# A change to a kernel

A Trainium2 kernel in raw Bass. Each change is traced through the code before it is run; then its result is given, and at the end why.

## The inputs

From the reference program:

~~~python
kernel_name = 'mk_hybrid_d1_jaxref_r8_5ee010'
~~~

The reference program's inputs, by name, type and shape:

~~~text
L0_attn_a_tokens: float32 [8, 256, 128]
L0_attn_a_Wq: float32 [128, 256]
L0_attn_a_Wkv: float32 [128, 1280]
L0_attn_a_Wout: float32 [1024, 128]
L0_attn_b_W: float32 [32, 128]
L0_attn_b_b: float32 [32]
L0_ffn_gate_w: float32 [32, 128]
L0_ffn_expert_gate: float32 [32, 64, 128]
L0_ffn_expert_up: float32 [32, 64, 128]
L0_ffn_expert_down: float32 [32, 128, 64]
L0_ffn_shared_gate_w: float32 [64, 128]
L0_ffn_shared_up_w: float32 [64, 128]
L0_ffn_shared_down_w: float32 [128, 64]
~~~

## The kernel

This version passes the check below. Parts that the changes do not touch are left out, as marked.

~~~python
from contextlib import ExitStack
import numpy as np
import concourse.bass as bass
from concourse import mybir
F32 = mybir.dt.float32
F32R = mybir.dt.float32r
I32 = mybir.dt.int32
ALU = mybir.AluOpType
ACT = mybir.ActivationFunctionType
AX = mybir.AxisListType
P = 128
B, L, D = 8, 256, 128
T = B * L
NT = T // P
# ... lines 15 to 17 left out
NG = H // HG
NS = B * NG
E, I, TOPK, NGRP, TOPG = 32, 64, 8, 8, 4
EPG = E // NGRP
K = 32
CT = 4
CH = CT * P
NC = T // CH
NU = 2 * NC
NE = E // 2
NP = NE + 1
LAG = 4
RING = 5
# ... lines 31 to 48 left out
W2, W0, W1 = 5, 6, 7
G0, D0, MB = 1, 5, 0
# ... lines 51 to 56 left out
class Turns:
    def __init__(self):
        self.at = {}
        self.count = {MB: 0, W2: 0, W0: 0, W1: 0}
    def add(self, bank, *job):
        self.count[bank] += 1
        self.at[job] = (bank, self.count[bank])
def attention_turns(turns):
# ... lines 65 to 80 left out
    for k, job in enumerate(order):
        turns.add((W0, W1, W2)[k % 3], *job)
# ... lines 83 to 85 left out
    for k, job in enumerate(order):
        turns.add((W0, W1)[k % 2], *job)
def expert_turns(turns):
    for u in range(NU + 1):
        if u + 1 < NU:
            turns.add(MB, "px", u + 1)
            turns.add(MB, "pl", u + 1)
        if u:
            turns.add(MB, "fo", u - 1)
        if 2 <= u < NC + 2:
            turns.add(W1, "mx", u - 2)
            turns.add(W1, "ml", u - 2)
            turns.add(W1, "mb", u - 2)
            turns.add(MB, "mu", u - 2)
            turns.add(W1, "mo", u - 2)
        if u + 1 < NU:
            turns.add(MB, "pc", u + 1)
def up_banks():
    at, last = {}, {}
    for u in range(NU):
        for p in range(NE):
            bank = (UB[p % 2] if u == 0 else UB[((u - 1) * NE + p) % 3])
            at[u, p] = bank, last.get(bank)
            last[bank] = u * NP + p
    return at
def after(engine, semaphore, count):
    if count <= 0:
        return
    engine.wait_ge(semaphore, count)
def hybrid_layer(nc, x_in, wa_in, wo_in, wb_in, bb_in, gw_in, wf_in, sd_in, band, wdram, out):
    turns = Turns()
    attention_turns(turns)
    expert_turns(turns)
    up_bank = up_banks()
    with ExitStack() as ctx:
        def sb(name, shape, dt=F32):
            return ctx.enter_context(nc.sbuf_tensor(name, shape, dt))
        X = sb("X", [P, NT * D])
        ident = sb("ident", [P, P])
# ... lines 125 to 131 left out
        wout = sb("wout", [P, H * DV // P, D])
# ... lines 133 to 146 left out
        x32 = sb("x32", [P, CH])
        fxh0 = sb("fxh0", [P, CH], F32R)
        fxl0 = sb("fxl0", [P, CH], F32R)
# ... lines 150 to 163 left out
        wTs = sb("wTs", [E, CH])
        PS = ctx.enter_context(nc.psum_tensor("PS", [P, 8, 512], F32))
        Z = Sems(ctx, nc, "full0 full5 full6 full7 free0 free5 free6 free7")
        ld = Sems(ctx, nc, "in_x0 in_x in_wv0 in_wv1 in_wq in_wp in_wo in_wf0 in_wf1 in_sd in_gw in_wb in_bb zeroed")
        cs = Sems(ctx, nc, "id0 id half rid ind0 ind rm rf sel fpad zero sel1 sdz wah wal wfh wfl sdh sdl")
# ... lines 169 to 175 stand in the diff
            bank, k = turns.at[job]
            return Z(f"full{bank}"), k
        def freed(*job):
            bank, k = turns.at[job]
            return Z(f"free{bank}"), k
        def bank_of(*job):
            return turns.at[job][0]
        def free_of(*job):
            return Z(f"free{turns.at[job][0]}")
# ... lines 185 to 222 left out
        with ExitStack() as rest:
            def rb(name, shape, dt=F32):
                return rest.enter_context(nc.sbuf_tensor(name, shape, dt))
            wbc0 = rb("wbc0", [P, NE, CH])
            sil = rb("sil", [P, 2, CH])
            hb = rb("hb", [P, RING, CH])
            hh = rb("hh", [P, RING, CH], F32R)
            hl = rb("hl", [P, RING, CH], F32R)
            hhs = rb("hhs", [P, CH], F32R)
            oT = rb("oT", [P, CH])
            fxh1 = rb("fxh1", [P, CH], F32R)
            fxl1 = rb("fxl1", [P, CH], F32R)
            xm32 = rb("xm32", [P, CH])
            xnm = rb("xnm", [P, 2, CT, P])
            wbc1 = rb("wbc1", [P, NE, CH])
# ... lines 238 to 256 left out
        out_tiles = out.rearrange("(t p) d -> p t d", p=P)
        band_taps = band.rearrange("t (p q) -> p t q", q=BW + 1)
        band_rows = band[:, 0:P * BW].rearrange("t (p q) -> p t q", q=BW)
        def Xt(tile, n=1):
            return X[:, tile * D:(tile + n) * D]
        def pair(u, p):
# ... lines 263 to 268 stand in the diff
            sp.dma_start(X[:, 0:2 * D].rearrange("p (t d) -> p t d", d=D), x_tiles[:, 0:2, :]).then_inc(ld("in_x0"), 16)
            for name, cols in FIRST_WEIGHTS:
                sp.dma_start(wa[:, cols], wa_in[:, cols]).then_inc(ld(name), 16)
            sp.dma_start(X[:, 2 * D:NT * D].rearrange("p (t d) -> p t d", d=D), x_tiles[:, 2:NT, :]).then_inc(ld("in_x"), 16)
            sp.dma_start(wout[:, :, :], wo_in.rearrange("(k p) d -> p k d", p=P)).then_inc(ld("in_wo"), 16)
            sp.dma_start(gw[:, :], gw_in).then_inc(ld("in_gw"), 16)
            sp.dma_start(wb[:, :], wb_in).then_inc(ld("in_wb"), 16)
            sp.dma_start(bb[:, :], bb_in.partition_broadcast(P)).then_inc(ld("in_bb"), 16)
            for m in range(2):
                sp.dma_start(sdr[m * I:(m + 1) * I, :], sd_in).then_inc(ld("in_sd"), 16)
            def weight_piece(k):
                after(sp, cs("wfl"), k - 1)
                sp.dma_start(wfs[:, k % 2, :], wf_in[:, k * PC:(k + 1) * PC]).then_inc(ld(f"in_wf{k % 2}"), 16)
            weight_piece(0)
            weight_piece(1)
            sp.wait_ge(cs("zero"), 1)
            for t in range(NT):
                sp.dma_start(band_rows[:, t, :], zero[:, :]).then_inc(ld("zeroed"), 16)
            for k in range(2, PIECES):
                weight_piece(k)
            def spread_weights(u):
                sp.wait_ge(*freed("pc", u))
                for k in range(len(PARTS) - 1):
                    after(sp, F(f"bc{k}"), 32 * (u - 1))
                sp.dma_start(wdram[u % 2, :, :], wTs[:, :]).then_inc(F("wput"), 16)
                sp.wait_ge(F("wput"), 16 * (u + 1))
                after(sp, F("h"), pair(u - 1, 0))
                if u == 0:
                    sp.wait_ge(*full("g", B - 1, NQ - 1))
                    sp.wait_ge(A("n2v"), 2 * B)
                if u == 1:
                    sp.wait_ge(*freed("y", B - 1, 1))
                rows = wdram[u % 2, :, :].rearrange("(s m) t -> m s t", m=2)
                for k in range(len(PARTS) - 1):
                    a, b = PARTS[k], PARTS[k + 1]
                    if u == 0 and b == NE:
                        sp.wait_ge(cs("wfl"), PIECES)
                    for m in range(2):
                        sp.dma_start(wbc[u % 2][m * I:(m + 1) * I, a:b, :],
                                     rows[m, a:b, :].partition_broadcast(I)).then_inc(F(f"bc{k}"), 16)
            def store(c):
                sp.wait_ge(*freed("fo", NC + c))
                sp.dma_start(out_tiles[:, c * CT:(c + 1) * CT, :],
                             Xt(c * CT, CT).rearrange("p (t d) -> p t d", d=D)).then_inc(fin_out, 16)
            spread_weights(0)
            for u in range(NU):
                if u > NC:
# ... lines 316 to 323 stand in the diff
            g.memset(ident[:, :], 0.0).then_inc(cs("id0"), 1)
            g.memset(half[:, 0:1], 0.5).then_inc(cs("half"), 1)
            g.memset(half[:, 1:2], -0.5).then_inc(cs("half"), 1)
            g.iota(rowid[:, :], pattern=[[0, 1]], base=0, channel_multiplier=1).then_inc(cs("rid"), 1)
            pool.wait_ge(cs("id0"), 1)
            g.affine_select(out=ident[:, :], in_=ident[:, :], compare_op=ALU.not_equal, fill=1.0, base=0,
                            pattern=[[-1, P]], channel_multiplier=1).then_inc(cs("id"), 1)
            pool.wait_ge(cs("half"), 2)
            def inverse_deviation(r):
                pool.wait_ge(A("mv"), 2 * (r + 1))
                after(pool, A("xn"), 2 * r)
                g.tensor_scalar(veA[:, :], mvA[:, :, 1], LN_EPS, None, ALU.add).then_inc(A("ve"), 1)
# ... lines 336 to 355 left out
            def output_norms(q):
                pool.wait_ge(*freed("nt", q))
# ... lines 358 to 362 left out
            def last_output_norms(it):
                q = B - 1
                pool.wait_ge(*freed("nt", q))
                signal = A("sr") if it else A("sr_half")
                g.tensor_tensor(sr[:, it, :], n2o[:, it, :], half[:, 0:1].to_broadcast([P, H]), ALU.pow).then_inc(signal, 1)
# ... lines 368 to 373 left out
            def prep_deviation(u):
                pool.wait_ge(F("p_mv"), CT * (u + 1))
                after(pool, F("p_xn"), CT * u)
                g.tensor_scalar(ve[:, :], mv[:, :, 1], LN_EPS, None, ALU.add).then_inc(F("p_ve"), 1)
# ... lines 378 to 383 left out
            def prep_low(u):
                pool.wait_ge(*freed("px", u))
                g.tensor_tensor(fxl[u % 2][:, :], x32[:, :], fxh[u % 2][:, :].bitcast(F32), ALU.subtract).then_inc(F("p_xl"), 1)
# ... lines 387 to 410 left out
            def mix_deviation(c):
                pool.wait_ge(M("m_mv"), CT * (c + 1))
                after(pool, M("m_xn"), CT * c)
                g.tensor_scalar(mve[:, :], mmv[:, :, 1], LN_EPS, None, ALU.add).then_inc(M("m_ve"), 1)
# ... lines 415 to 419 left out
                g.tensor_tensor(mshift[:, :], mnmean[:, :], mrstd[:, :], ALU.mult).then_inc(M("m_sh"), 1)
            def hidden_low(u, p):
                n = pair(u, p)
                pool.wait_ge(F("hh"), n + 1)
                after(pool, F("dn"), n - RING + 1)
# ... lines 425 to 431 stand in the diff
                    if u == 0 and p == 2:
                        last_output_norms(0)
                    if u == 0 and p == 5:
                        last_output_norms(1)
                    if u == 0 and p == 6:
                        last_output_scales()
                    if p == (3 if u else 4) and u + 1 < NU:
                        prep_low(u + 1)
                    if p == 12 and 1 <= u <= NC:
                        mix_deviation(u - 1)
                    if p == 14 and u + 2 < NU:
                        prep_deviation(u + 2)
        @block.scalar
        def _(act):
            s = nc.scalar
            def first_weights_high(k):
                name, cols = FIRST_WEIGHTS[k]
                act.wait_ge(ld(name), 16)
                s.activation(wah[:, cols], wa[:, cols], ACT.Copy).then_inc(cs("wah"), 1)
            first_weights_high(0)
            first_weights_high(1)
            def tokens_high(n):
                act.wait_ge(*full("xT", n))
                if n:
                    act.wait_ge(*full("g", n - 1, NQ - 1))
                s.activation(xTh[:, :], PS[:, bank_of("xT", n), 0:L], ACT.Copy).then_inc(A("xTh"), 1)
            def keep_values(n, t, k):
                act.wait_ge(*full("v", n, t, k))
                after(act, A("av"), NG * (n - 1))
                s.activation(v[:, n % 2, t, k * 512:(k + 1) * 512], PS[:, bank_of("v", n, t, k), :],
                             ACT.Copy).then_inc(free_of("v", n, t, k), 1)
            def square_values(n, t):
                act.wait_ge(*freed("v", n, t, 0))
                act.wait_ge(*freed("v", n, t, 1))
                after(act, A("n2v"), 2 * n + t)
                s.activation(sqv[:, :], v[:, n % 2, t, :], ACT.Square).then_inc(A("sqv"), 1)
            def square_pairs(n, t):
                act.wait_ge(*full("qk", n, t))
                after(act, A("n2q"), 2 * (n - 1) + t + 1)
                s.activation(sqqk[:, t, :], PS[:, bank_of("qk", n, t), :], ACT.Square).then_inc(free_of("qk", n, t), 1)
            def keep_group(n, j):
                act.wait_ge(*full("g", n, j))
                after(act, A("S"), 2 * (NG * (n - 1) + (2 if j == 0 else NG)))
                s.activation(qk[:, j, :], PS[:, bank_of("g", n, j), :], ACT.Copy).then_inc(free_of("g", n, j), 1)
# ... lines 476 to 482 left out
            def keep_output(i):
                b, g = divmod(i, NG)
                act.wait_ge(A("av"), i + 1)
                if b >= 2:
                    act.wait_ge(*freed("F", b - 2, g))
                s.activation(Osb[:, b % 2, g, :], PS[:, O0, :], ACT.Copy).then_inc(A("Oc"), 1)
                if b >= 1:
                    act.wait_ge(*full("nb", b - 1))
                s.activation(sqO[:, g, :], PS[:, O0, :], ACT.Square).then_inc(A("sqO"), 1)
            def keep_norms(q):
                act.wait_ge(*full("nb", q))
                if q:
                    act.wait_ge(*full("nt", q - 1))
                s.activation(n2T[:, :], PS[:, bank_of("nb", q), 0:L], ACT.Copy).then_inc(free_of("nb", q), 1)
            def keep_factors(q):
                act.wait_ge(*full("ft", q))
                if q:
                    act.wait_ge(*full("F", q - 1, NG - 1))
                s.activation(FT[:, :], PS[:, bank_of("ft", q), 0:L], ACT.Copy).then_inc(free_of("ft", q), 1)
# ... lines 502 to 504 left out
            def weight_high(k):
                act.wait_ge(ld(f"in_wf{k % 2}"), 16 * (k // 2 + 1))
                s.activation(wfh[:, k * PC:(k + 1) * PC], wfs[:, k % 2, :], ACT.Copy).then_inc(cs("wfh"), 1)
            def prep_normalise(u, tiles=range(CT)):
                act.wait_ge(F("p_sh"), u + 1)
                if u:
                    act.wait_ge(*full("px", u - 1))
# ... lines 512 to 514 left out
            def prep_tokens(u):
                act.wait_ge(*full("px", u))
                after(act, F("p_xl"), u)
                if u:
                    act.wait_ge(*full("pl", u - 1))
                s.activation(x32[:, :], PS[:, bank_of("px", u), :], ACT.Copy).then_inc(F("p_x32"), 1)
                s.activation(fxh[u % 2][:, :], PS[:, bank_of("px", u), :], ACT.Copy).then_inc(free_of("px", u), 1)
            def prep_scores(u):
                act.wait_ge(*full("pl", u))
                s.activation(th0[:, :], PS[:, bank_of("pl", u), 0:CT * E], ACT.Tanh, scale=0.5).then_inc(free_of("pl", u), 1)
                act.wait_ge(*freed("pl", u))
                after(act, F("p_ms"), u)
                s.activation(sc[:, :], th0[:, :], ACT.Copy, bias=0.5, scale=0.5).then_inc(F("p_sc"), 1)
            def prep_weights(u):
                act.wait_ge(*full("pc", u))
                after(act, F("wput"), 16 * u)
                s.activation(wTs[:, :], PS[0:E, bank_of("pc", u), :], ACT.Copy).then_inc(free_of("pc", u), 1)
# ... lines 532 to 536 left out
            square_values(0, 0)
# ... lines 538 to 541 left out
            square_values(0, 1)
# ... lines 543 to 548 left out
            for b in range(B):
# ... lines 550 to 556 left out
                if more:
                    keep_values(n, 0, 0)
                    keep_values(n, 0, 1)
                if b:
                    keep_norms(q)
# ... lines 562 to 570 stand in the diff
                weight_high(NG * b + 1)
                if b == B - 2:
                    prep_tokens(0)
                if last:
                    prep_weights(0)
# ... lines 576 to 592 left out
                if b == 0:
                    act.wait_ge(ld("in_sd"), 32)
                    s.activation(wfh[:, WSD:WSD + P], sdr[:, :], ACT.Copy).then_inc(cs("sdh"), 1)
# ... lines 596 to 599 left out
            def gate(u, p):
                n = pair(u, p)
                act.wait_ge(F("G"), n + 1)
                rows = P if p < NE else I
                after(act, F("h"), n - 1)
                s.activation(sil[0:rows, n % 2, :], PS[0:rows, G0 + n % 2, :], ACT.Silu).then_inc(F("silu"), 1)
            def hidden_high(u, p):
                n = pair(u, p)
                act.wait_ge(F("h"), n + 1)
                if p < NE:
                    after(act, F("dn"), n - RING + 1)
                    s.activation(hh[:, n % RING, :], hb[:, n % RING, :], ACT.Copy).then_inc(F("hh"), 1)
                else:
                    after(act, F("dn"), pair(u - 1, NE) + 1)
                    s.activation(hhs[0:I, :], hb[0:I, n % RING, :], ACT.Copy).then_inc(F("hh"), 1)
            def keep_sum(u):
                act.wait_ge(F("dn"), pair(u, NE) + 1)
                if u:
                    act.wait_ge(*full("fo", u - 1))
                s.activation(oT[:, :], PS[:, D0, :], ACT.Copy).then_inc(F("oT"), 1)
            def mix_normalise(c, tiles):
                act.wait_ge(M("m_sh"), c + 1)
                if c >= 2:
                    act.wait_ge(*full("mo", c - 2))
                for t in tiles:
                    s.activation(xnm[:, c % 2, t, :], Xt(c * CT + t), ACT.Identity, bias=mshift[:, t:t + 1],
                                 scale=mrstd[:, t:t + 1]).then_inc(M("m_xn"), 1)
            def mix_put(c):
                act.wait_ge(M("m_w"), c + 1)
                act.wait_ge(ld("zeroed"), 16 * NT)
                for t in range(CT):
                    s.dma_start(band_taps[:, c * CT + t:c * CT + t + 1, 0:K], wS[:, c % 2, t:t + 1, :]).then_inc(M("m_put"), 16)
            def mix_get(c):
                act.wait_ge(M("m_put"), 16 * CT * (c + 1))
                if c:
                    act.wait_ge(*full("mu", c - 1))
                s.dma_start(band4[:, :, :], band_rows[:, c * CT:(c + 1) * CT, :]).then_inc(M("m_get"), 16)
            def mix_tokens(c):
                act.wait_ge(*full("mx", c))
                if c:
                    act.wait_ge(*full("ml", c - 1))
                s.activation(xm32[:, :], PS[:, bank_of("mx", c), :], ACT.Copy).then_inc(free_of("mx", c), 1)
# ... lines 642 to 645 left out
            def mix_band(c):
                act.wait_ge(*full("mb", c))
                if c:
                    act.wait_ge(*full("mo", c - 1))
                s.activation(bs1[:, :, :], PS[:, bank_of("mb", c), :].rearrange("p (t l) -> p t l", t=CT),
                             ACT.Copy).then_inc(free_of("mb", c), 1)
            for u in range(NU):
                first = u == 0
                for p in range(NP):
                    if p == LAG - 1 and u:
                        keep_sum(u - 1)
# ... lines 657 to 659 left out
                    elif u:
                        hidden_high(u - 1, NE)
                    if first:
                        if p == 0:
                            keep_norms(B - 1)
                        if p == 2:
# ... lines 666 to 672 stand in the diff
                    if u + 1 < NU:
                        if p in (0, 1) and not first:
                            prep_normalise(u + 1, range(p * CT // 2, (p + 1) * CT // 2))
                        if p == (3 if first else 2):
                            prep_tokens(u + 1)
                        if p == (5 if first else 4):
                            prep_scores(u + 1)
                        if p == (15 if first else 13):
                            prep_weights(u + 1)
                    if 2 <= u < NC + 2:
                        if p == 3:
# ... lines 684 to 697 stand in the diff
            dve.wait_ge(cs("rid"), 1)
            v_.tensor_scalar(rowm[:, :], rowid[:, :], HG - 1, None, ALU.bitwise_and).then_inc(cs("rm"), 1)
            dve.wait_ge(cs("rm"), 1)
            v_.tensor_copy(rowf[:, :], rowm[:, :]).then_inc(cs("rf"), 1)
            dve.wait_ge(cs("rf"), 1)
# ... lines 703 to 705 left out
            def token_stats(r):
                if r == 1:
                    dve.wait_ge(ld("in_x"), 16)
                for t in range(2):
                    v_.bn_stats(stA[:, t, :], Xt(2 * r + t)).then_inc(A("stats"), 1)
# ... lines 711 to 714 left out
            def normalise(r):
                dve.wait_ge(A("rstd"), r + 1)
                if r:
                    dve.wait_ge(*full("xT", r - 1))
                for t in range(2):
                    v_.tensor_scalar(xnA[:, t, :], Xt(2 * r + t), mvA[:, t, 0:1], rsA[:, t:t + 1],
                                     ALU.subtract, ALU.mult).then_inc(A("xn"), 1)
            def tokens_low(n):
                dve.wait_ge(A("xTh"), n + 1)
                v_.tensor_tensor(xTl[:, :], PS[:, bank_of("xT", n), 0:L], xTh[:, :].bitcast(F32),
                                 ALU.subtract).then_inc(free_of("xT", n), 1)
            def value_norms(n, t):
                dve.wait_ge(A("sqv"), 2 * n + t + 1)
                v_.tensor_reduce(n2[:, n % 3, t, 2 * H:3 * H], sqv[:, :].rearrange("p (h d) -> p h d", d=DV),
                                 AX.X, ALU.add).then_inc(A("n2v"), 1)
            def pair_norms(n, t):
                dve.wait_ge(*freed("qk", n, t))
                v_.tensor_reduce(n2[:, n % 3, t, 0:2 * H], sqqk[:, t, :].rearrange("p (h d) -> p h d", d=DK),
                                 AX.X, ALU.add).then_inc(A("n2q"), 1)
# ... lines 734 to 739 left out
            def squares(i):
                if i >= NS:
                    return
                for f in range(2):
                    dve.wait_ge(A("relu"), 2 * i + f + 1)
                    after(dve, A("av"), i - 1)
                    v_.scalar_tensor_tensor(aT[:, i % 2, 2 * f:2 * f + 2, :], PS[:, S0 + 2 * f:S0 + 2 * f + 2, :], 0.0,
                                            rl[:, f, :, :], ALU.max, ALU.mult).then_inc(A("a"), 1)
            def gather_norms(q):
                dve.wait_ge(*full("nt", q))
# ... lines 750 to 753 left out
            def output_factors(q):
# ... lines 755 to 764 left out
                if q:
                    dve.wait_ge(*full("ft", q - 1))
# ... lines 767 to 771 left out
                v_.tensor_tensor(low, by_group, high, ALU.subtract).then_inc(A("f"), 1)
            def scale_output(q, g):
                dve.wait_ge(*full("F", q, g))
                if q:
                    dve.wait_ge(*full("y", q - 1, 1))
                dve.wait_ge(A("Oc"), NG * q + g + 1)
                v_.tensor_tensor(OTs[:, g, :], Osb[:, q % 2, g, :], PS[:, bank_of("F", q, g), :],
                                 ALU.mult).then_inc(free_of("F", q, g), 1)
            def add_attention(q, it):
                dve.wait_ge(*full("y", q, it))
                v_.tensor_tensor(Xt(2 * q + it), Xt(2 * q + it), PS[:, bank_of("y", q, it), 0:P], ALU.add).then_inc(
                    free_of("y", q, it), 1)
            def weight_low(k):
                dve.wait_ge(cs("wfh"), k + 1)
                v_.tensor_tensor(wfl[:, k * PC:(k + 1) * PC], wfs[:, k % 2, :], wfh[:, k * PC:(k + 1) * PC].bitcast(F32),
                                 ALU.subtract).then_inc(cs("wfl"), 1)
            def prep_stats(u):
                if u < NC:
                    dve.wait_ge(*freed("y", 2 * u + 1, 1))
                else:
                    dve.wait_ge(*freed("mo", u - NC))
                for t in range(CT):
                    v_.bn_stats(stats[:, t, :], Xt((u % NC) * CT + t)).then_inc(F("p_stats"), 1)
# ... lines 795 to 798 left out
            def group_scores(u):
                dve.wait_ge(F("p_sc"), u + 1)
                v_.tensor_reduce(gs[:, :, 0:NGRP], sc[:, :].rearrange("p (t g e) -> p t g e", t=CT, e=EPG), AX.X,
                                 ALU.add).then_inc(F("p_gs"), 1)
# ... lines 803 to 822 left out
            def choose_experts(u):
# ... lines 824 to 826 left out
                v_.tensor_reduce(ws[:, :], m8[:, :, :], AX.X, ALU.add).then_inc(F("p_ws"), 1)
            def combine(u):
                dve.wait_ge(F("p_mr"), CT * (u + 1))
                v_.tensor_tensor(wsel[:, :, :], ms[:, :, :], mr[:, :, :], ALU.subtract).then_inc(F("p_wsel"), 1)
                dve.wait_ge(F("p_ws"), u + 1)
                v_.reciprocal(winv[:, :], ws[:, :]).then_inc(F("p_winv"), 1)
                dve.wait_ge(F("p_winv"), u + 1)
                dve.wait_ge(F("p_wsel"), u + 1)
                if u:
                    dve.wait_ge(*full("pc", u - 1))
                v_.scalar_tensor_tensor(comb[:, :, :], winv[:, :].unsqueeze(2).to_broadcast([P, CT, E]), 1e12, wsel[:, :, :],
                                        ALU.min, ALU.mult).then_inc(F("p_comb"), 1)
# ... lines 839 to 846 left out
            def first_weights_low(k):
                cols = FIRST_WEIGHTS[k][1]
                dve.wait_ge(cs("wah"), k + 1)
                v_.tensor_tensor(wal[:, cols], wa[:, cols], wah[:, cols].bitcast(F32), ALU.subtract).then_inc(cs("wal"), 1)
# ... lines 851 to 882 left out
            squares(0)
# ... lines 884 to 887 left out
            for b in range(B):
# ... lines 889 to 897 left out
                squares(NG * b + 1)
# ... lines 899 to 912 left out
                squares(NG * b + 2)
                if more:
                    value_norms(n, 0)
                    clear_norms(n, 0)
                if b == B - 4:
                    prep_stats(0)
                if more:
# ... lines 920 to 928 stand in the diff
                squares(NG * b + 4)
                if n + 1 < B:
                    tokens_low(n + 1)
                if b == 0:
                    dve.wait_ge(cs("sdh"), 1)
                    v_.tensor_tensor(wfl[0:I, WSD:WSD + P], sdr[0:I, :], wfh[0:I, WSD:WSD + P].bitcast(F32),
                                     ALU.subtract).then_inc(cs("sdl"), 1)
                if r >= 0:
                    add_attention(r, 1)
# ... lines 938 to 941 left out
            def hidden(u, p):
                n = pair(u, p)
                dve.wait_ge(F("silu"), n + 1)
                if p < NE:
                    bank = up_bank[u, p][0]
                    dve.wait_ge(F("U"), u * NE + p + 1)
                    v_.tensor_tensor(PS[:, bank, :], sil[:, n % 2, :], PS[:, bank, :], ALU.mult).then_inc(F("t"), 1)
                    dve.wait_ge(F("t"), u * NE + p + 1)
                    part = next(k for k in range(len(PARTS) - 1) if p < PARTS[k + 1])
                    dve.wait_ge(F(f"bc{part}"), 32 * (u + 1))
                    after(dve, *low_of(n - RING))
                    v_.tensor_tensor(hb[:, n % RING, :], PS[:, bank, :], wbc[u % 2][:, p, :], ALU.mult).then_inc(F("h"), 1)
                else:
                    after(dve, *low_of(n - RING))
                    v_.tensor_tensor(hb[0:I, n % RING, :], sil[0:I, n % 2, :], PS[I:P, G0 + n % 2, :],
                                     ALU.mult).then_inc(F("h"), 1)
            def shared_low(u):
                dve.wait_ge(F("hh"), pair(u, NE) + 1)
                v_.tensor_tensor(hhs[I:P, :], hb[0:I, pair(u, NE) % RING, :], hhs[0:I, :].bitcast(F32),
                                 ALU.subtract).then_inc(F("hls"), 1)
            def add_experts(u):
                c = u % NC
                dve.wait_ge(*full("fo", u))
                v_.tensor_tensor(Xt(c * CT, CT), Xt(c * CT, CT), PS[:, bank_of("fo", u), :], ALU.add).then_inc(
                    free_of("fo", u), 1)
            def mix_stats(c):
                dve.wait_ge(*freed("fo", c))
                for t in range(CT):
                    v_.bn_stats(mstats[:, t, :], Xt(c * CT + t)).then_inc(M("m_stats"), 1)
# ... lines 971 to 974 left out
            def mix_logits(c):
                dve.wait_ge(*full("ml", c))
                v_.tensor_tensor(lb[:, :, :], PS[:, bank_of("ml", c), 0:CT * K].rearrange("p (t k) -> p t k", t=CT),
                                 bb[:, :].unsqueeze(1).to_broadcast([P, CT, K]), ALU.add).then_inc(free_of("ml", c), 1)
                dve.wait_ge(*freed("ml", c))
# ... lines 980 to 982 left out
                v_.tensor_tensor(ls[:, :, :], lb[:, :, :], mx[:, :].unsqueeze(2).to_broadcast([P, CT, K]),
                                 ALU.subtract).then_inc(M("m_ls"), 1)
            def mix_weights(c):
                dve.wait_ge(M("m_e"), c + 1)
                v_.tensor_reduce(es[:, :], ee[:, :, :], AX.X, ALU.add).then_inc(M("m_es"), 1)
# ... lines 988 to 993 left out
            def mix_halo(c):
                dve.wait_ge(*full("mu", c))
                if c:
                    dve.wait_ge(*full("mo", c - 1))
                v_.tensor_copy(bs2[:, :, :], PS[0:K, bank_of("mu", c), 0:CT // 2 * P].rearrange("p (t l) -> p t l", l=P)).then_inc(
                    free_of("mu", c), 1)
            def add_mix(c):
                dve.wait_ge(*full("mo", c))
                v_.tensor_tensor(Xt(c * CT, CT), Xt(c * CT, CT), PS[:, bank_of("mo", c), :], ALU.add).then_inc(
                    free_of("mo", c), 1)
            scale_output(B - 2, 2)
            scale_output(B - 2, 3)
            for u in range(NU):
                first = u == 0
                for p in range(NP):
                    hidden(u, p)
                    if p == 0 and u:
                        shared_low(u - 1)
                    if first:
                        if p == 0:
                            prep_stats(1)
                        if p == 2:
# ... lines 1016 to 1037 stand in the diff
                    if u + 1 < NU:
                        if p == (6 if first else 5):
                            group_scores(u + 1)
                        if p == 7:
                            choose_groups(u + 1)
                        if p == (9 if first else 8):
                            mask_scores(u + 1)
                        if p == (10 if first else 9):
                            choose_experts(u + 1)
                        if p == (12 if first else 10):
                            combine(u + 1)
                    if p == 6 and u:
                        add_experts(u - 1)
                    if p == 12 and 1 <= u <= NC:
# ... lines 1052 to 1059 stand in the diff
                return nc.tensor.matmul(o, w, m, start=start, stop=stop)
            def split3(o, wh_, wl_, mh_, ml_, start=True, stop=True):
                mm(o, wh_, mh_, start, False)
                mm(o, wh_, ml_, False, False)
                return mm(o, wl_, mh_, False, stop)
            filled = {MB: 0, W2: 0, W0: 0, W1: 0}
            def turn(*job):
                bank, k = turns.at[job]
                filled[bank] += 1
                assert filled[bank] == k, (job, bank, k, filled[bank])
                after(pe, Z(f"free{bank}"), k - 1)
                return bank, Z(f"full{bank}")
            def transpose_tokens(n):
                pe.wait_ge(A("xn"), 2 * (n + 1))
                bank, done = turn("xT", n)
                for t in range(2):
                    last = nc.tensor.transpose(PS[:, bank, t * P:(t + 1) * P], xnA[:, t, :], ident[:, :])
                last.then_inc(done, 1)
# ... lines 1078 to 1080 left out
            def values(n, t, k):
                bank, done = turn("v", n, t, k)
                by_token(n, t, W_V + 512 * k, bank).then_inc(done, 1)
            def pairs(n, t):
                bank, done = turn("qk", n, t)
                by_token(n, t, W_QK, bank).then_inc(done, 1)
            def group(n, j):
                bank, done = turn("g", n, j)
# ... lines 1089 to 1092 left out
                last.then_inc(done, 1)
            def score(i):
# ... lines 1095 to 1098 left out
                pe.wait_ge(*freed("g", b, jq))
                pe.wait_ge(*freed("g", b, 1))
# ... lines 1101 to 1121 left out
            def norms(q):
                pe.wait_ge(A("sqO"), NG * (q + 1))
                bank, done = turn("nb", q)
# ... lines 1125 to 1128 left out
                last.then_inc(done, 1)
            def transpose_norms(q):
                pe.wait_ge(*freed("nb", q))
                bank, done = turn("nt", q)
                for it in range(2):
                    last = nc.tensor.transpose(PS[:, bank, it * P:(it + 1) * P], n2T[:, it * P:(it + 1) * P], ident[:, :])
                last.then_inc(done, 1)
            def transpose_factors(q):
                pe.wait_ge(A("f"), q + 1)
                bank, done = turn("ft", q)
                for it in range(2):
                    last = nc.tensor.transpose(PS[:, bank, it * P:(it + 1) * P], Fpad[:, it, :], ident[:, :])
                last.then_inc(done, 1)
            def spread_factors(q, pair_of_groups):
                pe.wait_ge(*freed("ft", q))
                groups = (2 * pair_of_groups, 2 * pair_of_groups + 1)
                turns_of = [turn("F", q, g) for g in groups]
                for s in range(2):
                    for g, (bank, done) in zip(groups, turns_of):
                        rows = slice(SLOT * g, SLOT * (g + 1))
                        last = mm(PS[:, bank, s * L:(s + 1) * L], sel[rows, s, :], FT[rows, :], True, True)
                        if s == 1:
                            last.then_inc(done, 1)
            def project(q, it):
                for g in range(NG):
                    pe.wait_ge(*freed("F", q, g))
                bank, done = turn("y", q, it)
                nk = H * DV // P
                for k in range(nk):
                    last = mm(PS[:, bank, 0:P], OTs[:, k // 2, (k % 2) * L + it * P:(k % 2) * L + (it + 1) * P], wout[:, k, :],
                              k == 0, k == nk - 1)
                last.then_inc(done, 1)
            def prep_transpose(u):
                pe.wait_ge(F("p_xn"), CT * (u + 1))
                bank, done = turn("px", u)
                for t in range(CT):
                    last = nc.tensor.transpose(PS[:, bank, t * P:(t + 1) * P], xnp[:, t, :], ident[:, :])
                last.then_inc(done, 1)
            def prep_logits(u):
                pe.wait_ge(F("p_x32"), u + 1)
                bank, done = turn("pl", u)
                for t in range(CT):
                    last = mm(PS[:, bank, t * E:(t + 1) * E], x32[:, t * P:(t + 1) * P], gw[:, :], True, True)
                last.then_inc(done, 1)
            def prep_combine(u):
                pe.wait_ge(F("p_comb"), u + 1)
                bank, done = turn("pc", u)
                for t in range(CT):
                    last = nc.tensor.transpose(PS[0:E, bank, t * P:(t + 1) * P], comb[:, t, :], ident[:, :])
                last.then_inc(done, 1)
            pe.wait_ge(cs("id"), 1)
            transpose_tokens(0)
            pe.wait_ge(*freed("xT", 0))
# ... lines 1182 to 1199 left out
            for b in range(B):
# ... lines 1201 to 1205 left out
                if more:
                    pe.wait_ge(*freed("xT", n))
# ... lines 1208 to 1248 left out
            def gate_up(u, p):
# ... lines 1250 to 1254 left out
                if p == NE:
                    cols = slice(WS0, WS0 + P)
                    split3(PS[:, G0 + n % 2, :], wfh[:, cols], wfl[:, cols], xh_, xl_).then_inc(F("G"), 1)
                    return
                cols = slice(WG0 + p * P, WG0 + (p + 1) * P)
                split3(PS[:, G0 + n % 2, :], wfh[:, cols], wfl[:, cols], xh_, xl_).then_inc(F("G"), 1)
# ... lines 1261 to 1265 left out
                if bank == W0 and used is None:
                    pe.wait_ge(Z(f"free{W0}"), turns.count[W0])
                cols = slice(WU0 + p * P, WU0 + (p + 1) * P)
                split3(PS[:, bank, :], wfh[:, cols], wfl[:, cols], xh_, xl_).then_inc(F("U"), 1)
            def down(u, p):
                n = pair(u, p)
                pe.wait_ge(*low_of(n))
                if p == 0:
                    after(pe, F("oT"), u)
                    if u == 0:
                        pe.wait_ge(Z(f"free{W2}"), turns.count[W2])
                if p < NE:
                    cols = slice(WD0 + p * P, WD0 + (p + 1) * P)
                    split3(PS[:, D0, :], wfh[:, cols], wfl[:, cols], hh[:, n % RING, :], hl[:, n % RING, :],
                           start=p == 0, stop=False).then_inc(F("dn"), 1)
                else:
                    cols = slice(WSD, WSD + P)
                    mm(PS[:, D0, :], wfh[:, cols], hhs[:, :], False, False)
                    mm(PS[:, D0, :], wfl[:, cols], hhs[:, :], False, True).then_inc(F("dn"), 1)
            def transpose_sum(u):
                pe.wait_ge(F("oT"), u + 1)
                bank, done = turn("fo", u)
                for t in range(CT):
                    last = nc.tensor.transpose(PS[:, bank, t * P:(t + 1) * P], oT[:, t * P:(t + 1) * P], ident[:, :])
                last.then_inc(done, 1)
            def mix_transpose(c):
                pe.wait_ge(M("m_xn"), CT * (c + 1))
                bank, done = turn("mx", c)
                for t in range(CT):
                    last = nc.tensor.transpose(PS[:, bank, t * P:(t + 1) * P], xnm[:, c % 2, t, :], ident[:, :])
                last.then_inc(done, 1)
            def mix_logits(c):
                pe.wait_ge(*freed("mx", c))
                bank, done = turn("ml", c)
                for t in range(CT):
                    last = mm(PS[:, bank, t * K:(t + 1) * K], xm32[:, t * P:(t + 1) * P], wb[:, :], True, True)
                last.then_inc(done, 1)
            def mix_bands(c):
                pe.wait_ge(M("m_get"), 16 * (c + 1))
                bank, done = turn("mb", c)
                for t in range(CT):
                    last = nc.tensor.transpose(PS[:, bank, t * P:(t + 1) * P], band4[:, t, 0:P], ident[:, :])
                last.then_inc(done, 1)
            def mix_halo(c):
                bank, done = turn("mu", c)
                for j in range(CT // 2):
                    last = nc.tensor.transpose(PS[0:K, bank, j * P:(j + 1) * P], band4[:, 2 * j, P:BW], ident[:, :])
                last.then_inc(done, 1)
            def mix_apply(c):
                pe.wait_ge(*freed("mb", c))
                pe.wait_ge(*freed("mu", c))
                bank, done = turn("mo", c)
# ... lines 1318 to 1322 left out
                last.then_inc(done, 1)
# ... lines 1324 to 1328 left out
            for u in range(NU):
                pe.wait_ge(F("p_xl"), u + 1)
                first = u == 0
                for p in range(NP):
                    n = pair(u, p)
                    if n >= LAG and p != LAG:
                        down(*divmod(n - LAG, NP))
# ... lines 1336 to 1338 left out
                    if first:
                        if p == 0:
                            spread_factors(B - 2, 1)
                            norms(B - 1)
                        if p == 1:
                            project(B - 2, 0)
                        if p == 2:
# ... lines 1346 to 1359 stand in the diff
                        if p == (3 if first else 2):
                            prep_transpose(u + 1)
                        if p == (5 if first else 4):
                            prep_logits(u + 1)
                        if p == (14 if first else 12):
                            prep_combine(u + 1)
                    if p == 6 and u:
                        transpose_sum(u - 1)
# ... lines 1368 to 1381 stand in the diff
           L0_ffn_shared_down_w):
    def c(a):
        return np.ascontiguousarray(a)
    wq = np.asarray(L0_attn_a_Wq)
    wkv = np.asarray(L0_attn_a_Wkv).reshape(D, H, DK + DV)
    wk, wv = wkv[:, :, :DK], wkv[:, :, DK:]
    slots = np.zeros((2 * NQ, D, HG, 2, DK), np.float32)
    for g in range(NG):
        heads = slice(HG * g, HG * (g + 1))
        slots[WQ_G[g], :, :, g % 2] = wq.reshape(D, H, DK)[:, heads]
        slots[WK_G[g // 2], :, :, g % 2] = wk[:, heads]
    wa = np.concatenate([slots.transpose(1, 0, 2, 3, 4).reshape(D, 2 * NQ * P), wq, wk.reshape(D, H * DK), wv.reshape(D, H * DV)], axis=1)
    eg = np.asarray(L0_ffn_expert_gate).transpose(2, 0, 1).reshape(D, E * I)
    eu = np.asarray(L0_ffn_expert_up).transpose(2, 0, 1).reshape(D, E * I)
    ed = np.asarray(L0_ffn_expert_down).reshape(NE, 2, D, I).transpose(1, 3, 0, 2).reshape(2 * I, NE * D)
    sg = np.asarray(L0_ffn_shared_gate_w).T
    su = np.asarray(L0_ffn_shared_up_w).T
    return {
        "x": c(np.asarray(L0_attn_a_tokens).reshape(T, D)),
# ... lines 1401 to 1408 left out
def kernel(**inputs):
# ... lines 1410 to 1415 left out
    band = nc.dram_tensor("band_dram", (NT, P * (BW + 1)), F32, kind="Internal").ap()
    wdram = nc.dram_tensor("w_dram", (2, E, CH), F32, kind="Internal").ap()
    out = nc.dram_tensor("out_dram", (T, D), F32, kind="ExternalOutput").ap()
    hybrid_layer(nc, *args, band, wdram, out)
    r = run_bass_kernel_spmd(nc, [{f"{n}_dram": arrays[n] for n in INPUTS}], core_ids=[0])
    return r.results[0]["out_dram"].reshape(B, L, D)
~~~

## The check

Each version is built for the chip and then run in the instruction-level simulator with its race detector on. The run must end, and the outputs must be finite and agree with the reference within bounds. A version can fail by a data race, a semaphore race, a deadlock, NaN or inf, wrong values, a read of memory that it has not written, or a refusal by the build. The simulator fills memory that was never written with NaN and refuses most reads of bytes that still belong to an earlier tile.

## Change 1, to the kernel above

~~~diff
--- before.py
+++ after.py
@@ -169,7 +169,7 @@
         A = Sems(ctx, nc, "stats mv ve rstd xn xTh vraw sqv n2v n2q nm nm_v rr vi vc0 vc vp S relu a av Oc sqO "
                           "sr sr_half n th nmx rec f1 ff fhi f")
         F = Sems(ctx, nc, "p_stats p_mv p_ve p_nm p_rstd p_sh p_xn p_x32 p_xl p_th p_sc p_gs p_g8 p_gr p_gm p_gsel p_ms p_m8 p_mr "
-                          "p_ws p_wsel p_winv p_comb wput bc0 bc1 bc2 bc3 bc4 bc5 G U silu t h hh hl hls dn oT")
+                          "p_ws p_wsel p_winv p_comb wput bc0 bc1 bc2 bc3 bc4 bc5 G U silu t h hh hl hl_last hls dn oT oT_b fo_a sum_a")
         M = Sems(ctx, nc, "m_stats m_mv m_ve m_nm m_rstd m_sh m_xn m_mx m_ls m_e m_es m_er m_w m_put m_get m_bs2")
         fin_out = ctx.enter_context(nc.semaphore("out_written"))
         def full(*job):
@@ -263,6 +263,8 @@
             return u * NP + p
         def low_of(n):
             u, p = divmod(n, NP)
+            if n == NU * NP - 2:
+                return F("hl_last"), 1
             return (F("hl"), u * NE + p + 1) if p < NE else (F("hls"), u + 1)
         @block.sync
         def _(sp):
@@ -316,8 +318,10 @@
                     store(u - NC - 1)
                 if u + 1 < NU:
                     spread_weights(u + 1)
-            store(NC - 1)
-            sp.wait_ge(fin_out, 16 * NC)
+            sp.wait_ge(F("sum_a"), 1)
+            sp.dma_start(out_tiles[:, NT - CT:NT - CT // 2, :],
+                         Xt(NT - CT, CT // 2).rearrange("p (t d) -> p t d", d=D)).then_inc(fin_out, 16)
+            sp.wait_ge(fin_out, 16 * (NC + 1))
         @block.gpsimd
         def _(pool):
             g = nc.gpsimd
@@ -425,7 +429,7 @@
                 g.tensor_tensor(hl[:, n % RING, :], hb[:, n % RING, :], hh[:, n % RING, :].bitcast(F32),
                                 ALU.subtract).then_inc(F("hl"), 1)
             for u in range(NU):
-                for p in range(NE):
+                for p in range(NE if u < NU - 1 else NE - 1):
                     hidden_low(u, p)
                     if u == 0 and p == 0:
                         prep_deviation(1)
@@ -562,9 +566,9 @@
                 weight_high(NG * b)
                 relu(NG * b + 2)
                 if more:
-                    square_values(n, 0)
                     keep_values(n, 1, 0)
                     keep_values(n, 1, 1)
+                    square_values(n, 0)
                 keep_output(NG * b + 1)
                 if more:
                     square_values(n, 1)
@@ -666,7 +670,7 @@
                             prep_normalise(1)
                         if p == 8:
                             tanh_norms(B - 1)
-                        if p == 10:
+                        if p == 11:
                             keep_factors(B - 1)
                     if 2 <= u < NC + 2 and p == 0:
                         mix_tokens(u - 2)
@@ -684,14 +688,19 @@
                             mix_exp(u - 2)
                         if p == 5:
                             mix_put(u - 2)
-                        if p == 8:
+                        if p == 7:
                             mix_get(u - 2)
-                        if p == 12:
+                        if p == 11:
                             mix_band(u - 2)
                     if 1 <= u <= NC and p in (15, 16):
                         mix_normalise(u - 1, range((p - 15) * CT // 2, (p - 14) * CT // 2))
             hidden_high(NU - 1, NE)
-            keep_sum(NU - 1)
+            act.wait_ge(F("dn"), NU * NP)
+            act.wait_ge(*full("fo", NU - 2))
+            s.activation(oT[:, 0:CH // 2], PS[:, D0, 0:CH // 2], ACT.Copy).then_inc(F("oT"), 1)
+            act.wait_ge(*freed("fo", NU - 1))
+            s.dma_start(out_tiles[:, NT - CT // 2:NT, :],
+                        Xt(NT - CT // 2, CT // 2).rearrange("p (t d) -> p t d", d=D)).then_inc(fin_out, 16)
         @block.vector
         def _(dve):
             v_ = nc.vector
@@ -920,9 +929,9 @@
                     value_norms(n, 1)
                     clear_norms(n, 1)
                 weight_low(NG * b + 1)
-                squares(NG * b + 3)
                 if r >= 0:
                     add_attention(r, 0)
+                squares(NG * b + 3)
                 if b:
                     output_factors(q)
                 weight_low(NG * b + 2)
@@ -1016,22 +1025,23 @@
                             gather_norms(B - 1)
                         if p == 8:
                             output_factors(B - 1)
-                        if p == 11:
+                        if p == 12:
                             scale_output(B - 1, 0)
                             scale_output(B - 1, 1)
-                        if p == 13:
+                        if p == 14:
                             scale_output(B - 1, 2)
                             scale_output(B - 1, 3)
                         if p in (1, 3):
                             add_attention(B - 2, p // 2)
-                        if p in (15, 16):
-                            add_attention(B - 1, p - 15)
+                        if p == 16:
+                            add_attention(B - 1, 0)
+                            add_attention(B - 1, 1)
                     if 2 <= u < NC + 2:
                         if p == 2:
                             mix_logits(u - 2)
                         if p == 4:
                             mix_weights(u - 2)
-                        if p == 11:
+                        if p == 10:
                             mix_halo(u - 2)
                         if p == 13:
                             add_mix(u - 2)
@@ -1052,8 +1062,22 @@
                         mix_stats(u - 1)
                     if p == 14 and u + 2 < NU:
                         prep_stats(u + 2)
+            n = pair(NU - 1, NE - 1)
+            dve.wait_ge(F("hh"), n + 1)
+            dve.wait_ge(F("dn"), n - RING + 1)
+            v_.tensor_tensor(hl[:, n % RING, :], hb[:, n % RING, :], hh[:, n % RING, :].bitcast(F32),
+                             ALU.subtract).then_inc(F("hl_last"), 1)
             shared_low(NU - 1)
-            add_experts(NU - 1)
+            dve.wait_ge(F("dn"), NU * NP)
+            dve.wait_ge(*full("fo", NU - 2))
+            v_.tensor_copy(oT[:, CH // 2:CH], PS[:, D0, CH // 2:CH]).then_inc(F("oT_b"), 1)
+            h = CT // 2
+            bank = bank_of("fo", NU - 1)
+            dve.wait_ge(F("fo_a"), 1)
+            v_.tensor_tensor(Xt(NT - CT, h), Xt(NT - CT, h), PS[:, bank, 0:h * P], ALU.add).then_inc(F("sum_a"), 1)
+            dve.wait_ge(*full("fo", NU - 1))
+            v_.tensor_tensor(Xt(NT - h, h), Xt(NT - h, h), PS[:, bank, h * P:CT * P], ALU.add).then_inc(
+                free_of("fo", NU - 1), 1)
         @block.tensor
         def _(pe):
             def mm(o, w, m, start, stop):
@@ -1346,14 +1370,15 @@
                             transpose_norms(B - 1)
                         if p == 3:
                             project(B - 2, 1)
-                        if p == 10:
+                        if p == 11:
                             transpose_factors(B - 1)
-                        if p == 11:
+                        if p == 12:
                             spread_factors(B - 1, 0)
-                        if p == 13:
+                        if p == 14:
                             spread_factors(B - 1, 1)
-                        if p in (15, 16):
-                            project(B - 1, p - 15)
+                        if p == 16:
+                            project(B - 1, 0)
+                            project(B - 1, 1)
                     if 2 <= u < NC + 2 and p == 0:
                         mix_transpose(u - 2)
                     if u + 1 < NU:
@@ -1368,14 +1393,20 @@
                     if 2 <= u < NC + 2:
                         if p == 2:
                             mix_logits(u - 2)
-                        if p == 11:
+                        if p == 10:
                             mix_bands(u - 2)
                             mix_halo(u - 2)
                         if p == 13:
                             mix_apply(u - 2)
             for n in range(NU * NP - LAG, NU * NP):
                 down(*divmod(n, NP))
-            transpose_sum(NU - 1)
+            bank, done = turn("fo", NU - 1)
+            for ready, count, tiles, signal in ((F("oT"), NU, range(CT // 2), F("fo_a")),
+                                                (F("oT_b"), 1, range(CT // 2, CT), done)):
+                pe.wait_ge(ready, count)
+                for t in tiles:
+                    last = nc.tensor.transpose(PS[:, bank, t * P:(t + 1) * P], oT[:, t * P:(t + 1) * P], ident[:, :])
+                last.then_inc(signal, 1)
 INPUTS = ["x", "wa", "wo", "wb", "bb", "gw", "wf", "sd"]
 def layout(L0_attn_a_tokens, L0_attn_a_Wq, L0_attn_a_Wkv, L0_attn_a_Wout, L0_attn_b_W, L0_attn_b_b, L0_ffn_gate_w,
            L0_ffn_expert_gate, L0_ffn_expert_up, L0_ffn_expert_down, L0_ffn_shared_gate_w, L0_ffn_shared_up_w,
~~~

### Trace

**1. Hunks, in order.**
- Semaphores: adds `hl_last`, `oT_b`, `fo_a`, `sum_a`.
- `low_of`: n = NU*NP-2 now answers (`hl_last`, 1).
- SP: the last store becomes a half store behind `sum_a`; the final wait is 16*(NC+1).
- Pool: the last unit omits `hidden_low(NU-1, NE-1)`.
- ACT: `square_values(n, 0)` moves after two `keep_values`; `keep_factors` p 10→11; `mix_get` 8→7; `mix_band` 12→11; the tail copies half of `oT` and stores two tiles.
- DVE: `add_attention(r, 0)` moves before `squares(NG*b+3)`; the p numbers of `scale_output`, `add_attention` and `mix_halo` move; the tail gains an `hl` write, half an `oT` copy, and two half adds from bank MB.
- PE: matching p moves; the last `fo` transposes are split into two pairs.

**2. Constants.** T = 2048, CH = 512, so NC = 4 and NU = 8. NE = 16, NP = 17, and NU*NP = 136. `pair(7, 15)` = 119+15 = 134 = NU*NP-2, so the special case in `low_of` names exactly the dropped Pool job.

**3. Does any wait still expect the 128th `hl`?** Pool now reaches 127. `down(134)` asks for `hl_last`. In `hidden`, `low_of(n - RING)` goes up to n = 135, that is 130: u 7, p 11, `hl` 124. No wait asks for 128.

**4. Is the DVE write of `hl` slot 134%5 = 4 ordered?** Its last reader is `down(129)`, and `dve.wait_ge(F("dn"), n - RING + 1)` waits for 130. The earlier Pool write was waited on by that `down`, so it is ordered through PE. `hh` ≥ 135 covers `hidden_high(7, 15)`, which itself followed `h` ≥ 135, so the `hb` read is ordered too. The operands are SBUF and the output keeps the same F32R tile, which is legal.

**5. Can the tail hang?** PE's `down(134)` comes after the PE loop and needs `hl_last`. DVE issues that after `hidden(7, 16)`, which needs `gate_up(7, 16)`, inside the PE loop. `down(135)` needs `hls` 8 from `shared_low(7)`, which waits for `hh` 136. ACT's `hidden_high(7, 16)` waits for `h` 136 and `dn` 119. There is no cycle.

**6. `fin_out`.** The loop stores c = 0, 1, 2 at u = 5, 6, 7: 48. The SP half and the ACT half bring it to 80 = 16*5. Only the full total is waited for, so mixed increments cannot satisfy it early. The two stores cover tiles 12–13 and 14–15. SP waits for `sum_a`; ACT waits for `freed("fo", 7)`. Each follows the add that wrote its tiles.

**7. Moves in unit 0.** PE transposes factors at 11, spreads at 12 and 14, and projects twice at 16. ACT's `keep_factors` is at 11, and DVE scales at 12 and 14. The relative order of these jobs is unchanged, and `turn` asserts the count per bank. MB jobs px (3), pl (5) and pc (14) use another bank. `spread_weights(1)` needs `freed("y", B-1, 1)`, which DVE produces at u 0, p 16, before `hidden(1, 0)` needs `bc0` = 64. No cycle appears here.

**8. Mix moves.** `mix_get` at 7 follows `mix_put` at 5 and waits for `m_put`. In MB order, fo (6), mu (10) and pc (12) match `expert_turns`. W1 keeps mx, ml, mb, mo. `mix_halo` on DVE at 10 precedes `combine` at 10, and PE's pc is at 12. The overwrite of `band4` waits for `full("mu", c-1)`, which comes after mb on PE.

**9. Attention moves.** `value_norms(n, 0)` on DVE now waits until after `keep_values(n, 1, 1)`. The visible DVE work between `value_norms(n, 0)` and `value_norms(n, 1)` is `clear_norms` and an occasional `prep_stats(0)`. The second norm already needed those copies, so nothing new in that stretch can hold PE back. For `add_attention(r, 0)` before `squares(NG*b+3)`, the PE attention loop is left out; whether `project(r, 0)` precedes the use of that square cannot be seen.

**10. Tail read of bank D0 = 5.** ACT waits for `dn` 136 and `full("fo", 6)`, then reads `PS[:, D0, 0:CH // 2]`. DVE waits for the same two and reads `PS[:, D0, CH // 2:CH]`. Does anything order the two reads? ACT has also passed `hidden_high(7, 16)`, and DVE `shared_low(7)`; both come before `dn` 136. No wait joins the copies. The columns are disjoint, and the `oT` halves are disjoint, so no byte is shared. They do share one bank on all four quadrants. The Trainium skill's PSUM page says two engines on one bank and quadrant collide even for two reads and even at disjoint columns; readers then mostly get wrong data.

**11. Tail use of bank MB = 0.** PE waits for `oT` 8, transposes tiles 0 and 1 into columns 0–255 and raises `fo_a`. It then waits only for `oT_b` 1 and writes columns 256–511. DVE raises `oT_b` with its copy, then waits for `fo_a` and reads `PS[:, bank, 0:h * P]`. Is PE's second pair ordered with that read? `oT_b` precedes the read and `sum_a` is waited on by SP alone. PE therefore may write bank 0 while DVE reads it, in every quadrant. The byte ranges are disjoint (columns 0–255 against 256–511), so the values would be right if only bytes counted. At bank level this is a TensorE write beside a VectorE read, unordered.

**12. Do the earlier lines share banks like this?** Elsewhere in the printed code, `turn` waits for the previous `free` of the whole bank, and readers wait for the whole `full`. `squares` takes banks by halves of two whole banks after `relu`. D0 was read by ACT alone and reused after `oT`. The tail is the first printed place where two engines use one bank and quadrant unordered.

**13. Other bits.** Each fp32 transpose overwrites its own columns and nothing accumulates in bank 0, so cleared written-bits do no harm. The first-half data stays in place.

**14. Weighing.** Buffers, counts and progress close for every printed path. What remains are two unordered bank sharings: ACT and DVE reading bank 5, and PE writing bank 0 beside a DVE read of it. If conflicts are judged by bank, the tail should be reported as a race on any schedule, since no semaphore orders the pairs. If only bytes are compared, the version should pass. The check counts a bank conflict as a data race, so that is the forecast, with real doubt about how coarsely the detector judges.

Verdict before the run: it fails with a data race (chance of passing: 47 in 100).

### Result

The version failed with a data race.

~~~text
PsumBankConflict: PSUM bank conflict (core 0): DVE READ(PS) and the earlier Activation READ(PS) both use PSUM bank 5, partitions 0-31, and nothing orders them: the earlier instruction is Activation instruction #685 and engine DVE is only synchronized with Activation instructions through #684.
Prior Instruction I-2885 : ACT Activation wait:S[full0]>=32 out=[dt.float32@oT_set:[[512, 128], [1, 256]]] in=[dt.float32@PS_set+2560:[[4096, 128], [1, 256]], 0, 1, 0] func=ActivationFunctionType.Copy  update:S[oT]++1
Current Instruction I-5154 : DVE TensorCopy wait:S[full0]>=32 out=[dt.float32@oT_set+256:[[512, 128], [1, 256]]] in=[dt.float32@PS_set+2816:[[4096, 128], [1, 256]]]  update:S[oT_b]++1
~~~

## Trying a fix

Step 10 found it: Activation #685 and I-5154 read bank 5; DVE's waits reach only #684. Waiting for `oT` 8 orders DVE second. Step 11's bank 0 pair needs PE's second transposes after `sum_a`, so the first half's early add and store survive.

~~~diff
--- before.py
+++ after.py
@@ -1071,4 +1071,5 @@
             dve.wait_ge(F("dn"), NU * NP)
             dve.wait_ge(*full("fo", NU - 2))
+            dve.wait_ge(F("oT"), NU)
             v_.tensor_copy(oT[:, CH // 2:CH], PS[:, D0, CH // 2:CH]).then_inc(F("oT_b"), 1)
             h = CT // 2
@@ -1405,4 +1406,6 @@
                                                 (F("oT_b"), 1, range(CT // 2, CT), done)):
                 pe.wait_ge(ready, count)
+                if tiles.start:
+                    pe.wait_ge(F("sum_a"), 1)
                 for t in tiles:
                     last = nc.tensor.transpose(PS[:, bank, t * P:(t + 1) * P], oT[:, t * P:(t + 1) * P], ident[:, :])
~~~

DVE's bank 5 read now follows ACT's copy, and PE's second pair follows DVE's bank 0 read. The added waits form a chain: `oT`, then `fo_a` and `oT_b`, then `sum_a`, then `full0`; ACT's copy needs nothing from it, so no cycle appears. Counts do not change, and `oT_b` is still waited on for the SBUF read. The remaining risk is a hidden fault after the reported instruction, such as in the two final stores, which seems small. Chance of passing: 91 in 100.

The patched version passed the check.

The pass confirms the two added orders together; neither was run alone, so the `sum_a` wait is not proven needed for the check, and the patched version was not run on a chip. Both waits cure an unordered pair. They give up the overlap of the two `oT` copies and that of PE's second transposes with the first add. "needs PE's second transposes after `sum_a`" is too strong: DVE's first add waiting for the last `full` would also order the pair. The split stores stay.

## Why change 1 failed

The deciding rule, in the Trainium skill's PSUM page, is that two engines must be ordered per bank and quadrant, not per byte, reads included. Before the change, `keep_sum` let ACT alone read all of D0, and `add_experts` waited for the `full` of the whole last `fo`. For the second pair, a TensorE write beside a VectorE read falls under the same rule.

A chip can be harmed: that page measured ScalarE-read with VectorE-read raising `PSUM_COLLISION`, mostly with wrong data, when they overlap. Here the same two counts release both copies.

The trace in hindsight. The forecast was right, and step 10 decided it. Recounted: 136 down jobs, 127 Pool `hl` jobs, `low_of(130)` at 124, `fin_out` 80. The result settles step 14's doubt: the detector judges by bank, even for two reads. Step 11's pair was not reported, since the run stopped earlier; it is likely a fault by the same rule, and the patched version orders it. Step 9 rested partly on left-out attention lines; the patch leaves those moves in place, and the patched version passed with them.

To carry over. When work on PSUM is split between engines or overlapped, check that semaphores order every two accesses by different engines to the same bank and quadrant, reads included, even where their columns are disjoint.
